# A change to a kernel

A Trainium2 kernel in raw Bass. Each change is traced through the code before it is run; then its result is given, and at the end why.

## The inputs

The reference program's inputs, by name, type and shape:

~~~text
x: float32 [16, 512, 128]
adj: float32 [512, 512]
L0_gnn_alpha_train: float32 [512]
L0_gnn_w: float32 [128, 128]
L0_gnn_d: float32 [128]
L0_gnn_fc_in_w: float32 [128, 128]
L0_gnn_fc_in_b: float32 [128]
L1_gnn_W1: float32 [128, 128]
L1_gnn_b1: float32 [128]
L1_gnn_W2: float32 [128, 128]
L1_gnn_b2: float32 [128]
~~~

## The kernel

This version passes the check below. Parts that the changes do not touch are left out, as marked.

~~~python
import numpy as np
import concourse.bass as bass
from concourse import mybir
from contextlib import ExitStack
F32 = mybir.dt.float32
ALU = mybir.AluOpType
ACT = mybir.ActivationFunctionType
AX = mybir.AxisListType
P = 128
N = 512
T = N // P
D = 128
B = 16
C = B * D
STEPS = 8
DT = 1.0 / STEPS
LEAF = 16
LEVELS = [32, 64, 128, 256, 512]
EPS = 2.0 ** -24
LN_EPS = 1e-5
TINY = 1e-34
BIG = 1024.0
CHUNKS = 24
SWEEPS = 4
SMALLEST = 1e-17
CHAIN = 4
UNROLL = 4
NEWTON = 9
INV = 7
# ... lines 30 to 54 left out
class Chain:
    def __init__(self, eng, sem):
        self.eng, self.sem, self.n = eng, sem, 0
    def __call__(self, ins):
        self.post(ins)
        self.sync()
    def post(self, ins):
        ins.then_inc(self.sem, 1)
        self.n += 1
    def sync(self):
        self.eng.wait_ge(self.sem, self.n)
    def mark(self, ins):
        self.post(ins)
        return self.n
    def wait(self, number):
        self.eng.wait_ge(self.sem, number)
    def restart(self):
        self.sync()
        self.eng.sem_clear(self.sem)
        self.n = 0
def take(eng, sem):
    eng.wait_ge(sem, 1)
    eng.sem_clear(sem)
def wide(ap, n):
    return ap.unsqueeze(2).broadcast_to([ap.shape[0], ap.shape[1], n])
def eig_gnn(nc, x, adj, alpha, w, d, fcw, fcb, W1, b1, W2, b2, consts, out, stop=99):
    ctx = ExitStack()
    with ctx:
        def sb(name, shape):
            return ctx.enter_context(nc.sbuf_tensor(name, shape, F32))
        def sem(name):
            return ctx.enter_context(nc.semaphore(name))
        ps = [ctx.enter_context(nc.psum_tensor(f"ps{i}", [P, N], F32)) for i in range(8)]
        ident = sb("ident", [P, P + 1])
        iota = sb("iota", [P, N])
        step = sb("step", [P, 2 * N])
# ... lines 91 to 96 left out
        before = sb("before", [P, T, N])
# ... lines 98 to 116 left out
        A = sb("A", [P, T, N])
        AsT = sb("AsT", [P, T, N])
        U = sb("U", [P, T, N])
        m1 = sb("m1", [P, T, N])
        m2 = sb("m2", [P, T, N])
# ... lines 122 to 124 left out
        am = sb("am", [P, N + 8])
        qrow = sb("qrow", [P, N])
        small = sb("small", [P, 64])
        NL = N // LEAF
# ... lines 129 to 148 left out
        junk = sb("junk", [P, N])
# ... lines 150 to 169 left out
        s_am = sem("s_am")
# ... lines 171 to 174 left out
        s_tv = sem("s_tv")
# ... lines 176 to 264 left out
        split = ctx.enter_context(nc.sbuf_tensor("split", [P, 4, 2 * T], BF16))
# ... lines 266 to 273 left out
        NPART = 3
# ... lines 275 to 282 left out
        def windows(b):
            wl = max(b, P)
            return [(w, wl, range(w // P, (w + wl) // P)) for w in range(0, N, wl)]
        def window(b, j):
            wl = max(b, P)
            w0 = j * P // wl * wl
            return slice(w0, w0 + wl)
        def while_leaves_left(eng, more, ready, sweep, after=None):
            left = eng.alloc_register("leaves_left")
            eng.wait_ge(ready, 1)
            eng.sem_clear(ready)
            with eng.Fori(0, CHUNKS):
                eng.reg_load(left, more[0:1, 0:1].bitcast(mybir.dt.int32))
                with eng.If_ne(left, 0):
                    with eng.Fori(0, SWEEPS):
                        sweep()
                    if after:
                        after()
                    take(eng, ready)
        XN, AL, N2, NRM, NZ, SG, BETA, DLT, NDL, H2, R2, S, NKAP, NR2, INZ, RN = (small[:, i:i + 1] for i in range(16))
        KAP, AL2, SGZ, ALZ = (small[:, i:i + 1] for i in (24, 25, 26, 27))
        pc2, nextcol, ecol, again = (c4[:, i, :] for i in (9, 10, 11, 12))
        ucol, ucol0, pcol, qc, qc2, uc2, acol, xcol, anext = (c4[:, i, :] for i in (0, 1, 2, 3, 4, 5, 6, 7, 8))
        @block.sync
        def _(sp):
            sp.dma_start(m1[:, :, :], adj.rearrange("(j p) n -> p j n", p=P)).then_inc(ld_adj, 16)
            n = 0
            for dst, name in ((ident[:, :], "c_ident"), (step[:, :], "c_step"), (iota[:, :], "c_iota"),
# ... lines 311 to 327 left out
            sp.wait_ge(s_adjfree, 2)
            sp.dma_start(m1[:, :, :], consts["c_below"].rearrange("p (a b) -> p a b", a=T)).then_inc(ld_t, 16)
            sp.dma_start(m2[:, :, :], consts["c_next"].rearrange("p (a b) -> p a b", a=T)).then_inc(ld_t, 16)
            if stop <= 2:
                sp.wait_ge(s_tri, 1)
# ... lines 333 to 354 left out
        def _(pe):
# ... lines 356 to 358 left out
            for m in range(T):
                for j in range(T):
                    last = nc.tensor.matmul(ps[0][:, m:m + 1], m1[:, j, m * P:(m + 1) * P], ones[:, 0:1],
                                            start=(j == 0), stop=(j == T - 1))
            last.then_inc(s_cs, 1)
            for m in range(T):
                for j in range(T):
                    last = nc.tensor.transpose(ps[1 + m][:, j * P:(j + 1) * P], m1[:, j, m * P:(m + 1) * P],
                                               ident[:, 0:P])
                last.then_inc(s_at, 1)
            def spread(bank, column, t=0):
                for j in range(t, T):
                    last = nc.tensor.transpose(bank[:, j * P:(j + 1) * P], column[:, j:j + 1].broadcast_to([P, P]),
                                               ident[:, 0:P])
                return last
            def spread_column(t):
                take(pe, s_col)
                spread(ps[0], acol, t).then_inc(s_row, 1)
            def spread_product(t):
                take(pe, s_p)
                spread(ps[1], pcol, t).then_inc(s_au, 1)
# ... lines 380 to 452 left out
            if stop <= 2:
                return
            def count_left():
                take(pe, s_left)
                nc.tensor.matmul(ps[0][0:1, 0:1], qs[:, 8:9], ones[0:NL, 0:1], start=True, stop=True).then_inc(s_leftp, 1)
# ... lines 458 to 464 left out
            if stop <= 3:
                return
            for li, b in enumerate(LEVELS):
                final = b == N
                pe.wait_ge(s_z1, li + 1)
                if li == 0:
                    pe.wait_ge(s_v, 16 * (NL + T))
                else:
                    pe.wait_ge(s_vn, li)
                spread(ps[0], lam)
                spread(ps[1], lanes[:, 0, :]).then_inc(s_zr, 1)
                pe.wait_ge(s_par, li + 1)
                for w0, wl, js in windows(b):
                    win = slice(w0, w0 + wl)
                    for j in js:
                        nc.tensor.matmul(ps[0][:, win], split[:, 3, j:j + 1].broadcast_to([P, P]), perm16[:, j, win],
# ... lines 481 to 490 left out
                for r in range(T):
                    win = window(b, r)
                    js = range(win.start // P, win.stop // P)
                    for j in js:
                        last = nc.tensor.matmul(ps[4 + r][:, win], Vt[:, j, r * P:(r + 1) * P], m1[:, j, win],
                                                start=(j == js[0]), stop=(j == js[-1]))
                last.then_inc(s_srt, 1)
                pe.wait_ge(s_bm, li + 1)
                for w0, wl, js in windows(b):
                    for i in js:
                        for r in js:
                            last = nc.tensor.transpose(ps[i][:, r * P:(r + 1) * P], m2[:, r, i * P:(i + 1) * P],
                                                       ident[:, 0:P])
                last.then_inc(s_btp, 1)
                pe.wait_ge(s_x, li + 1)
                for w0, wl, js in windows(b):
                    for i in js:
                        for j in js:
                            last = nc.tensor.transpose(ps[4 + i][:, j * P:(j + 1) * P], m1[:, j, i * P:(i + 1) * P],
                                                       ident[:, 0:P])
                last.then_inc(s_xtp, 1)
                pe.wait_ge(s_bt, li + 1)
                pe.wait_ge(s_xt, li + 1)
                for w0, wl, js in windows(b):
                    win = slice(w0, w0 + wl)
                    for j in js:
                        for i in js:
                            lhs, rhs = (m3, A) if final else (A, m3)
                            last = nc.tensor.matmul(ps[j][:, win], lhs[:, i, j * P:(j + 1) * P], rhs[:, i, win],
                                                    start=(i == js[0]), stop=(i == js[-1]))
                last.then_inc(s_vp, 1)
            if stop <= 4:
                return
            pe.wait_ge(s_vn, len(LEVELS))
            for grp in range(T):
# ... lines 526 to 549 left out
            for n, grp in enumerate(reversed(range(T))):
# ... lines 551 to 559 left out
                for j in range(grp, T):
                    last = nc.tensor.matmul(ps[2 + j][:, :], m2[:, grp, j * P:(j + 1) * P], WX2,
                                            start=True, stop=True)
                last.then_inc(s_q3, 1)
# ... lines 564 to 601 left out
        def _(pool):
            if stop <= 2:
                return
            z = Chain(pool, s_z)
            ts, tt = nc.gpsimd.tensor_scalar, nc.gpsimd.tensor_tensor
            nc.gpsimd.memset(zt[:, :, :], 0.0).then_inc(s_rotd, 1)
            def sweep():
                take(pool, s_rot)
                for i in range(LEAF - 2, -1, -1):
                    sn, cs = rots[:, i, 0:1], rots[:, i, 1:2]
                    z.post(ts(zt[:, 0, :], Zq[:, i + 1, :], cs, None, ALU.mult))
                    z.post(ts(zt[:, 1, :], Zq[:, i, :], sn, None, ALU.mult))
                    z.post(ts(zt[:, 2, :], Zq[:, i, :], cs, None, ALU.mult))
                    z(ts(zt[:, 3, :], Zq[:, i + 1, :], sn, None, ALU.mult))
                    z.post(tt(Zq[:, i + 1, :], zt[:, 0, :], zt[:, 1, :], ALU.add))
                    z(tt(Zq[:, i, :], zt[:, 2, :], zt[:, 3, :], ALU.subtract))
                z.restart()
                nc.gpsimd.tensor_copy(zt[:, 0, 0:1], zt[:, 1, 0:1]).then_inc(s_rotd, 1)
# ... lines 620 to 622 left out
        def _(act):
            def layernorm_scalar(done):
                for j in range(T):
                    act.wait_ge(s_lnc, done + j + 1)
                    nc.scalar.activation(m1w[:, :], hT[:, j * C:(j + 1) * C] if done else h[:, j, :],
                                         ACT.Square).then_inc(s_lnq, 1)
                    act.wait_ge(s_lnv, done + j + 1)
                    nc.scalar.activation(lnv[:, 1, :], lnv[:, 0, :], ACT.Sqrt).then_inc(s_lns, 1)
            act.wait_ge(s_dsq, 1)
            nc.scalar.activation(c4[:, 9, :], c4[:, 8, :], ACT.Sqrt).then_inc(s_sq, 1)
            def householder(t):
                take(act, s_am)
                nc.scalar.activation(junk_a[:, t * P:N], am[:, t * P:N], ACT.Square, accum_out=XN).then_inc(s_xn, 1)
                take(act, s_n2)
                nc.scalar.activation(NRM, N2, ACT.Sqrt).then_inc(s_nrm, 1)
            act.wait_ge(ld_w, 16 * 9)
            nc.scalar.activation(c4[:, 13, :], al4[:, :], ACT.Exp, scale=-1.0).then_inc(s_exp, 1)
# ... lines 640 to 649 left out
            def store_state(grp, piece):
                if piece % 4 == 3:
                    take(act, s_tb)
                    b = ((grp - 1) % 4) * 4 + piece // 4
                    nc.scalar.activation(hT[:, b * N:(b + 1) * N], ps[6 + (piece // 4) % 2][:, :],
                                         ACT.Copy).then_inc(s_et, 1)
                if piece == 15:
                    take(act, s_mb)
                    for m in range(T):
                        last = nc.scalar.activation(h[:, m, grp * N:(grp + 1) * N], ps[2 + m][:, :], ACT.Copy)
                    last.then_inc(s_eh, 1)
# ... lines 661 to 667 left out
            if stop <= 2:
                return
            def sweep():
                take(act, s_q1)
                nc.scalar.activation(qs[:, 1:2], qs[:, 0:1], ACT.Sqrt).then_inc(s_q1r, 1)
                for i in range(LEAF - 2, -1, -1):
                    take(act, s_qr)
                    nc.scalar.activation(qr[:, 1, i:i + 1], qr[:, 0, i:i + 1], ACT.Sqrt).then_inc(s_qrr, 1)
                    if i == LEAF - 8:
                        take(act, s_q2)
                        nc.scalar.activation(qs[:, 3:4], qs[:, 2:3], ACT.Sqrt).then_inc(s_q2r, 1)
            while_leaves_left(act, more_a, s_morea, sweep)
            if stop <= 3:
                return
            for li, b in enumerate(LEVELS):
                act.wait_ge(s_zzq, li + 1)
# ... lines 684 to 701 left out
            if stop <= 4:
                return
            act.wait_ge(s_utp, 1)
            for grp in range(T):
                last = nc.scalar.activation(m2[:, grp, :], ps[grp][:, :], ACT.Copy)
            last.then_inc(s_ut, 1)
            for n in range(T):
# ... lines 709 to 723 left out
        def _(dve):
# ... lines 725 to 730 left out
            dmx, dsq, dis, dd = (c4[:, i, :] for i in (8, 9, 10, 11))
            c(nc.vector.tensor_reduce(rs, m1[:, :, :], AX.X, ALU.add))
            for j in range(T):
                c.post(nc.vector.scalar_tensor_tensor(out=junk[:, j * P:(j + 1) * P], in0=m1[:, j, j * P:(j + 1) * P], scalar=1.0,
                                                 in1=ident[:, 0:P], op0=ALU.mult, op1=ALU.mult,
                                                 accum_out=dg[:, j:j + 1]))
            c.sync()
            c(nc.vector.tensor_tensor(dgv, rs, dg, ALU.subtract))
            dve.wait_ge(s_cs, 1)
            c(nc.vector.tensor_tensor(deg, ps[0][:, 0:T], dgv, ALU.add))
            c(nc.vector.tensor_scalar(pos, deg, 0.0, None, ALU.is_gt))
            nc.vector.tensor_scalar(dmx, deg, TINY, None, ALU.max).then_inc(s_dsq, 1)
            dve.wait_ge(s_sq, 1)
            c(nc.vector.reciprocal(dis, dsq))
            t4 = c4[:, 12, :]
            c(nc.vector.tensor_tensor(t4, dis, dis, ALU.mult))
# ... lines 747 to 752 left out
            for m in range(T):
                dve.wait_ge(s_at, m + 1)
                c.post(nc.vector.tensor_tensor(A[:, m, :], ps[1 + m][:, :], m1[:, m, :], ALU.add))
            c.sync()
            a4, na4 = c4[:, 14, :], c4[:, 15, :]
            dve.wait_ge(s_exp, 1)
            c(nc.vector.tensor_scalar(a4, c4[:, 13, :], 1.0, None, ALU.add))
            c(nc.vector.reciprocal(a4, a4))
            c(nc.vector.tensor_scalar(a4, a4, 0.5 * DT, None, ALU.mult))
            c(nc.vector.tensor_scalar(na4, a4, -1.0, None, ALU.mult))
            for j in range(T):
                c.post(nc.vector.tensor_scalar(m3[:, j, :], m1[:, j, :], a4[:, j:j + 1], None, ALU.mult))
            c.sync()
            for j in range(T):
                last = nc.vector.scalar_tensor_tensor(out=m3[:, j, j * P:(j + 1) * P], in0=ident[:, 0:P],
                                                      scalar=na4[:, j:j + 1], in1=m3[:, j, j * P:(j + 1) * P],
                                                      op0=ALU.mult, op1=ALU.add)
            last.then_inc(s_as, 1)
            dve.wait_ge(s_as, 1)
            nc.vector.tensor_copy(junk[:, 0:1], ones[:, 0:1]).then_inc(s_adjfree, 2)
            dve.wait_ge(ld_w, 16 * 9)
            c(nc.vector.tensor_scalar(dcol[:, :], dcol[:, :], 0.0, 1.0, ALU.max, ALU.min))
            dve.wait_ge(s_wt, 1)
            c.post(nc.vector.tensor_copy(wT[:, :], ps[6][:, 0:P]))
            c.post(nc.vector.tensor_copy(fcwT[:, :], ps[6][:, P:2 * P]))
            c.post(nc.vector.tensor_scalar(dtI[:, :], ident[:, 0:P], DT, None, ALU.mult))
            c(nc.vector.tensor_scalar(Wp[:, :], ident[:, 0:P], 1.0 - DT, None, ALU.mult))
            nc.vector.tensor_scalar(wTd[:, :], wT[:, :], dcol[:, 0:1], None, ALU.mult).then_inc(s_wt2, 1)
            dve.wait_ge(s_we, 1)
            nc.vector.scalar_tensor_tensor(out=Wp[:, :], in0=ps[7][:, 0:P], scalar=DT, in1=Wp[:, :],
                                           op0=ALU.mult, op1=ALU.add).then_inc(s_wp, 1)
            dve.wait_ge(s_dr, 1)
            for j in range(T):
                c(nc.vector.scalar_tensor_tensor(out=A[:, j, :], in0=A[:, j, :], scalar=dis[:, j:j + 1],
                                                 in1=ps[0][:, :], op0=ALU.mult, op1=ALU.mult))
                c(nc.vector.tensor_scalar(A[:, j, :], A[:, j, :], -0.5, None, ALU.mult))
                c(nc.vector.scalar_tensor_tensor(out=A[:, j, j * P:(j + 1) * P], in0=ident[:, 0:P],
                                                 scalar=dd[:, j:j + 1], in1=A[:, j, j * P:(j + 1) * P],
                                                 op0=ALU.mult, op1=ALU.add))
            for n in range(B):
                j, grp = n % T, n // T
                dve.wait_ge(s_h0, n + 1)
                nc.vector.tensor_tensor(h[:, j, grp * N:(grp + 1) * N].rearrange("p (b d) -> p b d", b=4),
                                        ps[2 + n % 4][:, :].rearrange("p (b d) -> p b d", b=4),
                                        fcb_r[:, :].unsqueeze(1).broadcast_to([P, 4, D]), ALU.add).then_inc(s_he0, 1)
            nc.vector.tensor_copy(junk[:, 0:1], ones[:, 0:1]).then_inc(s_eh, 1)
            dve.wait_ge(ld_t, 32)
            h_ = Chain(dve, s_tv)
            stt, ts, tt = nc.vector.scalar_tensor_tensor, nc.vector.tensor_scalar, nc.vector.tensor_tensor
            column = lambda tab, t, k: tab[:, t:T, bass.ds(k, 1)].rearrange("p j o -> p (j o)")
            def householder(w0, kk, last=False):
                t = w0 // P
                k = w0 + kk
                nk = k if last else k + 1
                w = slice(w0, N)
                on = slice(t, T)
                def product(j):
                    if j < T:
                        h_.post(stt(out=m3[:, j, w], in0=A[:, j, w], scalar=1.0, in1=am[:, w],
                                    op0=ALU.mult, op1=ALU.mult, accum_out=xcol[:, j:j + 1]))
                def update_p(j):
                    if j < T:
                        h_.post(stt(out=A[:, j, w], in0=ps[1][:, w], scalar=uc2[:, j:j + 1], in1=A[:, j, w],
                                    op0=ALU.mult, op1=ALU.add))
                take(dve, s_row)
                tt(am[:, w], ps[0][:, w], step[:, bass.ds(N - 2 - kk, N - w0)], ALU.mult).then_inc(s_am, 1)
                h_.post(nc.vector.tensor_copy(AL, ps[0][:, bass.ds(nk, 1)]))
                h_.post(nc.vector.tensor_copy(drow[:, bass.ds(k, 1)], ps[0][:, bass.ds(k, 1)]))
                h_(tt(ucol0[:, on], acol[:, on], column(m1, t, k), ALU.mult))
                h_.post(ts(AL2, AL, AL, TINY, ALU.mult, ALU.max))
                h_.post(ts(SG, AL, 0.0, 0.5, ALU.is_ge, ALU.subtract))
                h_.post(nc.vector.tensor_copy(nextcol[:, on], column(A, t, nk)))
                h_.post(nc.vector.tensor_copy(ecol[:, on], column(m2, t, k)))
                take(dve, s_xn)
                h_.sync()
                tt(N2, AL2, XN, ALU.add).then_inc(s_n2, 1)
                product(t)
                product(t + 1)
                h_.post(stt(out=SGZ, in0=XN, scalar=0.0, in1=SG, op0=ALU.is_gt, op1=ALU.mult))
                h_.post(stt(out=ALZ, in0=XN, scalar=0.0, in1=AL, op0=ALU.is_gt, op1=ALU.mult))
                h_.post(ts(INZ, XN, 0.0, None, ALU.is_equal))
                take(dve, s_nrm)
                h_.post(nc.vector.reciprocal(RN, NRM))
                product(t + 2)
                h_.sync()
                h_.post(stt(out=RN, in0=RN, scalar=N2, in1=NRM, op0=ALU.mult, op1=ALU.add))
                product(t + 3)
                h_.sync()
                h_.post(stt(out=NDL, in0=SGZ, scalar=RN, in1=ALZ, op0=ALU.mult, op1=ALU.add))
                h_(ts(BETA, SGZ, RN, -1.0, ALU.mult, ALU.mult))
                stt(out=pcol[:, on], in0=nextcol[:, on], scalar=NDL, in1=xcol[:, on],
                    op0=ALU.mult, op1=ALU.add).then_inc(s_p, 1)
                h_.post(stt(out=H2, in0=BETA, scalar=NDL, in1=INZ, op0=ALU.mult, op1=ALU.subtract))
                h_(stt(out=ucol[:, on], in0=ecol[:, on], scalar=NDL, in1=ucol0[:, on], op0=ALU.mult, op1=ALU.add))
                h_.post(nc.vector.reciprocal(NR2, H2))
                h_.post(nc.vector.tensor_copy(am[:, bass.ds(k + 1, 1)], NDL))
                h_(stt(out=again[:, on], in0=nextcol[:, on], scalar=NDL, in1=xcol[:, on], op0=ALU.mult, op1=ALU.add))
                h_.post(ts(uc2[:, on], ucol[:, on], NR2, None, ALU.mult))
                h_.post(ts(pc2[:, on], again[:, on], NR2, None, ALU.mult))
                h_.post(tt(erow[:, bass.ds(k, 1)], AL, NDL, ALU.subtract))
                h_.post(nc.vector.tensor_copy(column(U, t, k), ucol[:, on]))
                take(dve, s_au)
                h_.sync()
                if last:
                    return
                h_.post(stt(out=junk[:, w], in0=ps[1][:, w], scalar=1.0, in1=am[:, w],
                            op0=ALU.mult, op1=ALU.mult, accum_out=S))
                h_(stt(out=anext[:, on], in0=uc2[:, on], scalar=ps[1][:, bass.ds(k + 1, 1)],
                       in1=nextcol[:, on], op0=ALU.mult, op1=ALU.add))
                h_.post(tt(KAP, S, NR2, ALU.mult))
                update_p(t + 1)
                update_p(t + 2)
                h_.sync()
                h_.post(stt(out=qc2[:, on], in0=uc2[:, on], scalar=KAP, in1=pc2[:, on], op0=ALU.mult, op1=ALU.add))
                update_p(t + 3)
                h_.sync()
                stt(out=acol[:, on], in0=qc2[:, on], scalar=NDL, in1=anext[:, on],
                    op0=ALU.mult, op1=ALU.add).then_inc(s_col, 1)
                update_p(t)
                h_.sync()
                for j in range(t, T):
                    h_.post(stt(out=A[:, j, w], in0=am[:, w], scalar=qc2[:, j:j + 1], in1=A[:, j, w],
                                op0=ALU.mult, op1=ALU.add))
                h_.sync()
            h_(nc.vector.tensor_copy(anext, column(A, 0, 0)))
            h_.restart()
            nc.vector.tensor_copy(acol, anext).then_inc(s_col, 1)
            for w0 in range(0, N, P // 2):
                if w0 % P:
                    h_(nc.vector.memset(am[:, w0 - P // 2:w0], 0.0))
                    h_.restart()
                final = w0 == N - P // 2
                with dve.Fori(0, P // 2 - (UNROLL if final else 0), UNROLL) as kk:
                    for n in range(UNROLL):
                        householder(w0, kk + n)
                    h_.restart()
            for n in range(UNROLL):
                householder(w0, P // 2 - UNROLL + n, n == UNROLL - 1)
            h_(nc.vector.memset(erow[:, N - 1:N + 2], 0.0))
            nc.vector.tensor_copy(junk[:, 0:1], ones[:, 0:1]).then_inc(s_tri, 1)
            if stop <= 2:
                return
            ln = Chain(dve, s_ln)
            per_batch = lambda ap: ap.rearrange("p (b d) -> p b d", b=B)
            def layernorm(j, done, a, b, centred, result):
                mean, var, sd = lnv[:, 2, :], lnv[:, 0, :], lnv[:, 1, :]
                if b is not None:
                    ln(nc.vector.tensor_tensor(centred, a, b, ALU.add))
                ln(nc.vector.tensor_reduce(mean, per_batch(centred), AX.X, ALU.add))
                ln(nc.vector.tensor_scalar(mean, mean, 1.0 / D, None, ALU.mult))
                nc.vector.tensor_tensor(per_batch(centred), per_batch(centred), wide(mean, D),
                                        ALU.subtract).then_inc(s_lnc, 1)
                dve.wait_ge(s_lnc, done + j + 1)
                dve.wait_ge(s_lnq, done + j + 1)
                ln(nc.vector.tensor_reduce(var, per_batch(m1w), AX.X, ALU.add))
                nc.vector.tensor_scalar(var, var, 1.0 / D, LN_EPS, ALU.mult, ALU.add).then_inc(s_lnv, 1)
                dve.wait_ge(s_lns, done + j + 1)
                ln(nc.vector.reciprocal(lnv[:, 3, :], sd))
                return nc.vector.tensor_tensor(per_batch(result), per_batch(centred), wide(lnv[:, 3, :], D), ALU.mult)
            dve.wait_ge(s_eh, 1)
            for j in range(T):
                ln(layernorm(j, 0, xs[:, j, :], h[:, j, :], h[:, j, :], xs[:, j, :]))
            q = Chain(dve, s_q)
            def magnitude(out, x):
                return nc.vector.scalar_tensor_tensor(out=out, in0=x, scalar=-1.0, in1=x, op0=ALU.mult, op1=ALU.max)
            U32 = mybir.dt.uint32
            R = NL
            nc.vector.memset(Vt[:, :, :], 0.0).then_inc(s_vz, 1)
            ae, dleaf, eleaf = m3[:, 0, :], m3[:, 1, :], m3[:, 2, :]
# ... lines 922 to 930 left out
            d0, e0 = qw[:, 0, :], qw[:, 1, :]
            q(nc.vector.tensor_tensor(junk[0:R, :], dleaf[0:R, :], leafsel[0:R, :], ALU.mult))
            q(nc.vector.tensor_reduce(d0, lane(junk[0:R, :]), AX.X, ALU.add))
            q(nc.vector.tensor_tensor(junk[0:R, :], eleaf[0:R, :], leafsel[0:R, :], ALU.mult))
            q(nc.vector.tensor_reduce(e0, lane(junk[0:R, :]), AX.X, ALU.add))
            q(nc.vector.tensor_scalar(d0, d0, 1.0, None, ALU.add))
            S1 = lambda i: qs[:, i:i + 1]
            LEFT, REV, FWD, RF = S1(8), S1(9), S1(10), S1(11)
# ... lines 939 to 941 left out
            D_, E_ = Dq[:, 0:LEAF], Eq[:, 0:LEAF]
# ... lines 943 to 953 left out
            W_ = lambda i: qw[:, i, :]
# ... lines 955 to 957 left out
            V_ = lambda i: qr[:, i, 0:LEAF]
            at = lambda tab, i: qr[:, tab, i:i + 1]
            X, ROOT, RI, U_, NSG, MAG, TT, FF, PP, GT, BM, GG, EM, SE, INJ, ER = range(16)
# ... lines 961 to 974 left out
            def picked(acc, arr, onehot, scratch):
                q.post(stt(out=scratch, in0=arr, scalar=1.0, in1=onehot, op0=ALU.mult, op1=ALU.mult, accum_out=acc))
            DL, DM, EL, DL1, DIF, E4, MLD, SG1, SG2, DEN, TWO, NTWO, MR = (S1(i) for i in range(12, 25))
            G0 = S1(25)
# ... lines 979 to 981 left out
            def two_by_two(n, slot):
                if (n, slot) == (0, 0):
                    q.post(nc.vector.reciprocal(RR, S1(1)))
                elif (n, slot) == (0, 1):
                    q.post(tt(SMM, DL, DL1, ALU.add))
# ... lines 987 to 990 left out
                elif (n, slot) == (1, 1):
                    q.post(ts(S1S, SMM, 0.0, 2.0, ALU.is_ge, ALU.mult))
                elif (n, slot) == (1, 2):
                    q.post(ts(S2S, DF, 0.0, 2.0, ALU.is_ge, ALU.mult))
                elif (n, slot) == (2, 0):
                    q.post(ts(RT, RT, 0.5, None, ALU.mult))
# ... lines 997 to 1022 left out
                elif (n, slot) == (6, 0):
                    ts(S1(2), HN, TINY, None, ALU.max).then_inc(s_q2, 1)
                elif (n, slot) == (6, 1):
                    q.post(tt(RZ, RZ, RT1, ALU.add))
                elif (n, slot) == (6, 2):
                    q.post(ts(SC, CS, 0.0, 2.0, ALU.is_ge, ALU.mult))
                elif (n, slot) == (6, 3):
                    q.post(ts(ST2, TB, 0.0, 2.0, ALU.is_lt, ALU.mult))
                elif (n, slot) == (7, 0):
                    take(dve, s_q2r)
                    q.post(nc.vector.reciprocal(RH, S1(3)))
                elif (n, slot) == (7, 1):
                    q.post(nc.vector.reciprocal(RZ, RZ))
                elif (n, slot) == (7, 2):
                    q.post(ts(SC, SC, -1.0, None, ALU.add))
# ... lines 1038 to 1047 left out
                elif (n, slot) == (9, 0):
                    q.post(nc.vector.reciprocal(HI, HN))
                elif (n, slot) == (9, 1):
                    q.post(stt(out=SCD, in0=SCD, scalar=BG, in1=ST2, op0=ALU.mult, op1=ALU.add))
# ... lines 1052 to 1081 left out
            def rotation(i):
                G, Fi, Bi = at(GG, i), qfb[:, i, 0:1], qfb[:, i, 1:2]
                stt(out=at(X, i), in0=G, scalar=G, in1=at(FF, i), op0=ALU.mult, op1=ALU.add).then_inc(s_qr, 1)
                q.post(ts(at(NSG, i), G, 0.0, 0.5, ALU.is_ge, ALU.subtract))
                ready = q.mark(magnitude(at(MAG, i), G))
                q.post(ts(qpair[:, DOT, i, 1:2], Bi, 2.0, None, ALU.mult))
                q.wait(ready)
                gt = q.mark(tt(at(GT, i + 1), Dq[:, i + 1:i + 2], at(PP, i + 2), ALU.subtract) if i < LEAF - 2 else
                            nc.vector.tensor_copy(at(GT, i + 1), Dq[:, i + 1:i + 2]))
                q.post(ts(qpair[:, NUM, i, 0:1], Fi, at(NSG, i), -1.0, ALU.mult, ALU.mult))
                num = q.mark(ts(qpair[:, NUM, i, 1:2], at(MAG, i), SMALLEST, -0.5, ALU.max, ALU.mult))
                q.wait(gt)
                q.post(tt(qpair[:, DOT, i, 0:1], Dq[:, i:i + 1], at(GT, i + 1), ALU.subtract))
                n = LEAF - 2 - i
                take(dve, s_qrr)
                inverse = q.mark(nc.vector.reciprocal(at(RI, i), at(ROOT, i)))
                two_by_two(n, 0)
                q.wait(inverse)
                q.post(ts(pr(WU, i), pr(NUM, i), at(RI, i), None, ALU.mult))
                step1 = q.mark(ts(at(U_, i), at(X, i), at(RI, i), at(RI, i), ALU.mult, ALU.mult))
                two_by_two(n, 1)
                q.wait(step1)
                turn = q.mark(stt(out=qraw[:, i, :], in0=at(U_, i).broadcast_to([R, 2]), scalar=3.0, in1=pr(WU, i),
                                  op0=ALU.subtract, op1=ALU.mult))
                two_by_two(n, 2)
                q.wait(turn)
                SIN, COS = qraw[:, i, 0:1], qraw[:, i, 1:2]
                dot = q.mark(stt(out=pr(JUNK, i), in0=qraw[:, i, :], scalar=1.0, in1=pr(DOT, i),
                                 op0=ALU.mult, op1=ALU.mult, accum_out=at(TT, i)))
                if i:
                    fb = q.mark(stt(out=qfb[:, i - 1, :], in0=qraw[:, i, :], scalar=at(EM, i - 1),
                                    in1=at(SE, i - 1).broadcast_to([R, 2]), op0=ALU.mult, op1=ALU.add))
                    q.wait(dot)
                    q.post(stt(out=at(GG, i - 1), in0=COS, scalar=at(TT, i), in1=at(BM, i), op0=ALU.mult, op1=ALU.subtract))
                    q.wait(fb)
                    ready = q.mark(ts(at(FF, i - 1), qfb[:, i - 1, 0:1], qfb[:, i - 1, 0:1], TINY, ALU.mult, ALU.max))
                    q.post(ts(at(PP, i + 1), SIN, at(TT, i), None, ALU.mult))
                    if i > 1:
                        q.post(tt(at(BM, i - 1), qfb[:, i - 1, 1:2], at(INJ, i - 2), ALU.subtract))
                    two_by_two(n, 3)
                    q.wait(ready)
                else:
                    q.wait(dot)
                    q.post(stt(out=at(ER, 0), in0=COS, scalar=at(TT, i), in1=Bi, op0=ALU.mult, op1=ALU.subtract))
                    q(ts(at(PP, i + 1), SIN, at(TT, i), None, ALU.mult))
            def sweep():
# ... lines 1128 to 1132 left out
                q(stt(out=lrow, in0=sm, scalar=0.0, in1=rit, op0=ALU.is_equal, op1=ALU.mult))
                q.post(nc.vector.tensor_reduce(LEFT, lrow, AX.X, ALU.max))
                q.post(stt(out=E_, in0=sm, scalar=0.0, in1=E_, op0=ALU.is_equal, op1=ALU.mult))
                q(tt(mrow, sm, rit, ALU.mult))
# ... lines 1137 to 1140 left out
                ohm, start = OHM[:, 0:LEAF], OHM[:, 1:LEAF + 1]
                q.post(nc.vector.tensor_reduce(MR, cand, AX.X, ALU.max))
                picked(DL, D_, ohl, W_(14))
                picked(EL, E_, ohl, W_(15))
                picked(DL1, Dq[:, 1:LEAF + 1], ohl, W_(16))
                q.sync()
                q.post(tt(DIF, DL1, DL, ALU.subtract))
                q.post(ts(E4, EL, EL, 4.0, ALU.mult, ALU.mult))
                q.post(ts(SG2, EL, 0.0, 2.0, ALU.is_ge, ALU.mult))
                q.post(ts(ohm, rit, MR, None, ALU.is_equal))
                q.post(stt(out=actm, in0=rit, scalar=MR, in1=W_(13), op0=ALU.is_gt, op1=ALU.mult))
                q(ts(NTWO, LEFT, MR, 1.0, ALU.subtract, ALU.not_equal))
                q.post(stt(out=S1(0), in0=DIF, scalar=DIF, in1=E4, op0=ALU.mult, op1=ALU.add))
                q(tt(SG1, DIF, EL, ALU.mult))
                ts(S1(0), S1(0), TINY, None, ALU.max).then_inc(s_q1, 1)
                q.post(ts(SG1, SG1, 0.0, 2.0, ALU.is_ge, ALU.mult))
                q.post(ts(SG2, SG2, -1.0, None, ALU.add))
                picked(DM, D_, ohm, W_(17))
                q.post(ts(actm, actm, NTWO, None, ALU.mult))
                q.post(ts(TWO, NTWO, -1.0, 1.0, ALU.mult, ALU.add))
                q.sync()
                q.post(stt(out=SG1, in0=SG1, scalar=-1.0, in1=SG2, op0=ALU.add, op1=ALU.mult))
                q.post(tt(MLD, DM, DL, ALU.subtract))
# ... lines 1164 to 1167 left out
                q(stt(out=DEN, in0=S1(1), scalar=SG1, in1=DIF, op0=ALU.mult, op1=ALU.add))
                q.post(nc.vector.reciprocal(DEN, DEN))
                q.post(tt(V_(SE), W_(18), E_, ALU.mult))
                q(ts(E4, E4, 0.5, None, ALU.mult))
# ... lines 1172 to 1177 left out
                q.post(tt(at(BM, top), at(SE, top), at(INJ, top - 1), ALU.subtract))
                q(ts(at(FF, top), at(SE, top), at(SE, top), TINY, ALU.mult, ALU.max))
                for i in range(top, -1, -1):
                    rotation(i)
# ... lines 1182 to 1196 left out
            def count_left():
                nc.vector.tensor_copy(S1(62), S1(61)).then_inc(s_left, 1)
                take(dve, s_leftp)
                nc.vector.tensor_copy(more_a[:, :], ps[0][0:1, 0:1]).then_inc(s_morea, 1)
                nc.vector.tensor_copy(more_g[:, :], ps[0][0:1, 0:1]).then_inc(s_moreg, 1)
                nc.vector.tensor_copy(more_p[:, :], ps[0][0:1, 0:1]).then_inc(s_morep, 1)
                nc.vector.tensor_copy(more_d[:, :], ps[0][0:1, 0:1]).then_inc(s_mored, 1)
            while_leaves_left(dve, more_d, s_mored, sweep, count_left)
            ts(lamq[:, :], D_, 1.0, None, ALU.subtract).then_inc(s_leaf, 1)
            if stop <= 3:
                return
            g = Chain(dve, s_m)
            L = lambda i: lanes[:, i, :]
# ... lines 1210 to 1213 left out
            def own_value(dst, src):
                for j in range(T):
                    g.post(stt(out=junk[:, j * P:(j + 1) * P], in0=src[:, j * P:(j + 1) * P], scalar=1.0,
                               in1=ident[:, 0:P], op0=ALU.mult, op1=ALU.mult, accum_out=dst[:, j:j + 1]))
                g.sync()
            sg, ae2, u = qrow, am[:, 0:N], U_row
            ORG = small[:, 20:21]
            OWN, LOWOWN, OWNPEN = own_m[:, 0, :], own_m[:, 1, :], own_m[:, 2, :]
            g.post(ts(sg[:, :], erow[:, 0:N], 0.0, 2.0, ALU.is_ge, ALU.mult))
            g(magnitude(ae2, erow[:, 0:N]))
            g(nc.vector.tensor_reduce(small[:, 21:22], ae2, AX.X, ALU.max))
            g(ts(junk[:, :], drow[:, :], 1.0, None, ALU.add))
            g(nc.vector.tensor_reduce(small[:, 22:23], junk[:, :], AX.X, ALU.max, apply_absolute_value=True))
            g(tt(ORG, small[:, 21:22], small[:, 22:23], ALU.max))
            g.post(ts(sg[:, :], sg[:, :], -1.0, None, ALU.add))
            g.post(ts(ae2, ae2, 2.0, None, ALU.mult))
            for i in range(15):
                g.post(nc.vector.memset(rows[i], 0.0))
            g.sync()
            g(nc.vector.memset(rows[7][:, N + 1:N + 2], 1.0))
            dve.wait_ge(s_v, 16 * (NL + T))
            for li, b in enumerate(LEVELS):
# ... lines 1236 to 1245 left out
                for j in range(T):
                    win = window(b, j)
                    g.post(stt(out=m3[:, j, win], in0=Vt[:, j, win], scalar=0.5 ** 0.5, in1=u[:, win],
                               op0=ALU.mult, op1=ALU.mult, accum_out=z4[:, j:j + 1]))
                g.sync()
                nc.vector.tensor_copy(small[:, 23:24], small[:, 22:23]).then_inc(s_z1, 1)
                dve.wait_ge(s_zr, li + 1)
# ... lines 1253 to 1256 left out
                g(nc.vector.tensor_copy(zr, ps[1][:, :]))
                g.post(nc.vector.tensor_reduce(bl, each(az), AX.X, ALU.max, apply_absolute_value=True))
                g(nc.vector.tensor_reduce(bz, each(zr), AX.X, ALU.max, apply_absolute_value=True))
                g(stt(out=tol, in0=bz, scalar=ORG, in1=bl, op0=ALU.mult, op1=ALU.max))
                g(ts(tol, tol, 8 * EPS, None, ALU.mult))
                g.post(tt(tol2, tol, tol, ALU.mult))
# ... lines 1263 to 1271 left out
                for j in range(T):
                    win = window(b, j)
                    if b < P:
                        g.post(stt(out=m3[:, j, win], in0=keyr[:, win], scalar=key4[:, j:j + 1], in1=own[:, li, :],
                                   op0=ALU.is_lt, op1=ALU.mult, accum_out=r1[:, j:j + 1]))
                    else:
                        g.post(ts(m3[:, j, win], keyr[:, win], key4[:, j:j + 1], None, ALU.is_lt, ALU.add,
                                  accum_out=r1[:, j:j + 1]))
                    g.post(stt(out=m2[:, j, win], in0=keyr[:, win], scalar=key4[:, j:j + 1],
                               in1=LOWOWN if b < P else before[:, j, win],
                               op0=ALU.is_equal, op1=ALU.mult, accum_out=r2[:, j:j + 1]))
                g.sync()
                g(tt(pos4, r1, r2, ALU.add))
                g(tt(pos4, pos4, base4[:, li, :], ALU.add))
                for j in range(T):
                    win = window(b, j)
                    g.post(ts(m1[:, j, win], iota[:, win], pos4[:, j:j + 1], None, ALU.is_equal))
                    g.post(ts(perm16[:, j, win], iota[:, win], pos4[:, j:j + 1], None, ALU.is_equal))
                zl, rest = lanes[:, 5:7, :].rearrange("p a t -> p (a t)"), lanes[:, 7:9, :].rearrange("p a t -> p (a t)")
# ... lines 1291 to 1296 left out
                g.post(nc.vector.tensor_copy(split[:, 2, :], rest))
                g(ts(split[:, 3, 0:T], key4, BIG / 2, None, ALU.is_ge))
                nc.vector.tensor_copy(small[:, 23:24], small[:, 22:23]).then_inc(s_par, 1)
                dve.wait_ge(s_sr, li + 1)
                zs, ds, z2, zz, w, fl, cc, pv, tau = (row(i) for i in (0, 1, 2, 4, 5, 6, 7, 8, 9))
                t1, t2, dp, rz, kp = (row(i) for i in (10, 11, 12, 13, 14))
                g.post(nc.vector.tensor_copy(zs, ps[2][:, :]))
                g.post(nc.vector.tensor_copy(ds, ps[3][:, :]))
                g(ts(kp, ps[0][:, :], 0.5, None, ALU.is_lt))
                g.post(nc.vector.tensor_copy(pv, kp))
                g(tt(z2, zs, zs, ALU.mult))
                g.post(nc.vector.memset(pv[:, 0::b], 0.0))
                g(ts(z2, z2, TINY, None, ALU.max))
                zd = row(3)
                g.post(tt(zd, z2, ds, ALU.mult))
                g.post(nc.vector.tensor_copy(zz, z2))
                g.post(nc.vector.tensor_copy(dp, ds))
                g.sync()
                for n in range(CHAIN + 1):
                    if n:
                        g.post(nc.vector.tensor_tensor_scan(zz, fl, z2, 0.0, ALU.mult, ALU.add))
                        g(nc.vector.tensor_tensor_scan(w, fl, zd, 0.0, ALU.mult, ALU.add))
                        g(nc.vector.reciprocal(rz, zz))
                        g(tt(t1, w, rz, ALU.mult))
                        g(tt(t1, t1, ds, ALU.subtract))
                        g(tt(t1, t1, fl, ALU.mult))
                        g(tt(dp, t1, ds, ALU.add))
                    if n == CHAIN:
                        break
# ... lines 1326 to 1411 left out
                def shifted(origin):
                    g(stt(out=far, in0=nact, scalar=-BIG / 3, in1=origin, op0=ALU.mult, op1=ALU.add))
                    for j in range(T):
                        win = window(b, j)
                        g.post(stt(out=Dm[:, j, :], in0=dall[:, win], scalar=far[:, j:j + 1], in1=pen[:, win],
                                   op0=ALU.subtract, op1=ALU.add))
                    g.sync()
# ... lines 1419 to 1487 left out
                g.sync()
                ts(L(29), sum1, TINY, None, ALU.max).then_inc(s_xq, 1)
                dve.wait_ge(s_xs, li + 1)
                g(nc.vector.reciprocal(sum2, L(30)))
# ... lines 1492 to 1553 left out
_INS = ["x", "adj", "L0_gnn_alpha_train", "L0_gnn_w", "L0_gnn_d", "L0_gnn_fc_in_w", "L0_gnn_fc_in_b",
        "L1_gnn_W1", "L1_gnn_b1", "L1_gnn_W2", "L1_gnn_b2"]
STOP = 99
def kernel(**inputs):
# ... lines 1558 to 1561 left out
    for name in _INS:
        a = np.ascontiguousarray(inputs[name])
        arrays[f"in_{name}"] = a
        args.append(nc.dram_tensor(f"in_{name}", a.shape, mybir.dt.from_np(a.dtype), kind="ExternalInput").ap())
    for name, table in shape_constants().items():
        a = np.ascontiguousarray(table, dtype=np.float32)
        arrays[name] = a
        consts[name] = nc.dram_tensor(name, a.shape, F32, kind="ExternalInput").ap()
    out = nc.dram_tensor("out_0", (B, N, D), F32, kind="ExternalOutput").ap()
# ... lines 1571 to 1574 left out
~~~

## The check

Each version is built for the chip and then run in the instruction-level simulator with its race detector on. The run must end, and the outputs must be finite and agree with the reference within bounds. A version can fail by a data race, a semaphore race, a deadlock, NaN or inf, wrong values, a read of memory that it has not written, or a refusal by the build. The simulator fills memory that was never written with NaN and refuses most reads of bytes that still belong to an earlier tile.

## Change 1, to the kernel above

~~~diff
--- before.py
+++ after.py
@@ -806,6 +806,7 @@
                 nk = k if last else k + 1
                 w = slice(w0, N)
                 on = slice(t, T)
+                busy = T - t > 2
                 def product(j):
                     if j < T:
                         h_.post(stt(out=m3[:, j, w], in0=A[:, j, w], scalar=1.0, in1=am[:, w],
@@ -814,66 +815,91 @@
                     if j < T:
                         h_.post(stt(out=A[:, j, w], in0=ps[1][:, w], scalar=uc2[:, j:j + 1], in1=A[:, j, w],
                                     op0=ALU.mult, op1=ALU.add))
+                    return h_.n
                 take(dve, s_row)
-                tt(am[:, w], ps[0][:, w], step[:, bass.ds(N - 2 - kk, N - w0)], ALU.mult).then_inc(s_am, 1)
-                h_.post(nc.vector.tensor_copy(AL, ps[0][:, bass.ds(nk, 1)]))
+                if not busy:
+                    h_.sync()
+                    tt(am[:, w], ps[0][:, w], step[:, bass.ds(N - 2 - kk, N - w0)], ALU.mult).then_inc(s_am, 1)
+                has_al = h_.mark(nc.vector.tensor_copy(AL, ps[0][:, bass.ds(nk, 1)]))
+                u_used = has_al - 1
                 h_.post(nc.vector.tensor_copy(drow[:, bass.ds(k, 1)], ps[0][:, bass.ds(k, 1)]))
-                h_(tt(ucol0[:, on], acol[:, on], column(m1, t, k), ALU.mult))
-                h_.post(ts(AL2, AL, AL, TINY, ALU.mult, ALU.max))
+                if busy:
+                    if u_used:
+                        h_.wait(u_used)
+                    has_x = h_.mark(tt(am[:, w], ps[0][:, w], step[:, bass.ds(N - 2 - kk, N - w0)], ALU.mult))
+                h_.post(tt(ucol0[:, on], acol[:, on], column(m1, t, k), ALU.mult))
+                h_.wait(has_al)
+                has_al2 = h_.mark(ts(AL2, AL, AL, TINY, ALU.mult, ALU.max))
                 h_.post(ts(SG, AL, 0.0, 0.5, ALU.is_ge, ALU.subtract))
                 h_.post(nc.vector.tensor_copy(nextcol[:, on], column(A, t, nk)))
-                h_.post(nc.vector.tensor_copy(ecol[:, on], column(m2, t, k)))
+                if busy:
+                    h_.wait(has_x)
+                    nc.vector.tensor_copy(ecol[:, on], column(m2, t, k)).then_inc(s_am, 1)
+                    product(t)
+                    product(t + 1)
+                else:
+                    h_.post(nc.vector.tensor_copy(ecol[:, on], column(m2, t, k)))
                 take(dve, s_xn)
-                h_.sync()
+                h_.wait(has_al2)
                 tt(N2, AL2, XN, ALU.add).then_inc(s_n2, 1)
-                product(t)
-                product(t + 1)
+                if busy:
+                    product(t + 2)
+                else:
+                    product(t)
+                    product(t + 1)
                 h_.post(stt(out=SGZ, in0=XN, scalar=0.0, in1=SG, op0=ALU.is_gt, op1=ALU.mult))
                 h_.post(stt(out=ALZ, in0=XN, scalar=0.0, in1=AL, op0=ALU.is_gt, op1=ALU.mult))
                 h_.post(ts(INZ, XN, 0.0, None, ALU.is_equal))
                 take(dve, s_nrm)
-                h_.post(nc.vector.reciprocal(RN, NRM))
-                product(t + 2)
-                h_.sync()
-                h_.post(stt(out=RN, in0=RN, scalar=N2, in1=NRM, op0=ALU.mult, op1=ALU.add))
+                inverse = h_.mark(nc.vector.reciprocal(RN, NRM))
                 product(t + 3)
-                h_.sync()
-                h_.post(stt(out=NDL, in0=SGZ, scalar=RN, in1=ALZ, op0=ALU.mult, op1=ALU.add))
-                h_(ts(BETA, SGZ, RN, -1.0, ALU.mult, ALU.mult))
+                h_.wait(inverse)
+                h_(stt(out=RN, in0=RN, scalar=N2, in1=NRM, op0=ALU.mult, op1=ALU.add))
+                has_u1 = h_.mark(stt(out=NDL, in0=SGZ, scalar=RN, in1=ALZ, op0=ALU.mult, op1=ALU.add))
+                has_beta = h_.mark(ts(BETA, SGZ, RN, -1.0, ALU.mult, ALU.mult))
+                h_.wait(has_u1)
                 stt(out=pcol[:, on], in0=nextcol[:, on], scalar=NDL, in1=xcol[:, on],
                     op0=ALU.mult, op1=ALU.add).then_inc(s_p, 1)
-                h_.post(stt(out=H2, in0=BETA, scalar=NDL, in1=INZ, op0=ALU.mult, op1=ALU.subtract))
-                h_(stt(out=ucol[:, on], in0=ecol[:, on], scalar=NDL, in1=ucol0[:, on], op0=ALU.mult, op1=ALU.add))
-                h_.post(nc.vector.reciprocal(NR2, H2))
-                h_.post(nc.vector.tensor_copy(am[:, bass.ds(k + 1, 1)], NDL))
-                h_(stt(out=again[:, on], in0=nextcol[:, on], scalar=NDL, in1=xcol[:, on], op0=ALU.mult, op1=ALU.add))
+                h_.wait(has_beta)
+                has_h = h_.mark(stt(out=H2, in0=BETA, scalar=NDL, in1=INZ, op0=ALU.mult, op1=ALU.subtract))
+                has_u = h_.mark(stt(out=ucol[:, on], in0=ecol[:, on], scalar=NDL, in1=ucol0[:, on],
+                                    op0=ALU.mult, op1=ALU.add))
+                h_.wait(has_h)
+                has_h = h_.mark(nc.vector.reciprocal(NR2, H2))
+                h_.post(stt(out=again[:, on], in0=nextcol[:, on], scalar=NDL, in1=xcol[:, on],
+                            op0=ALU.mult, op1=ALU.add))
+                has_p = h_.mark(nc.vector.tensor_copy(am[:, bass.ds(k + 1, 1)], NDL))
+                h_.wait(has_h)
                 h_.post(ts(uc2[:, on], ucol[:, on], NR2, None, ALU.mult))
-                h_.post(ts(pc2[:, on], again[:, on], NR2, None, ALU.mult))
+                h_.wait(has_p)
+                has_uc2 = h_.mark(ts(pc2[:, on], again[:, on], NR2, None, ALU.mult))
                 h_.post(tt(erow[:, bass.ds(k, 1)], AL, NDL, ALU.subtract))
                 h_.post(nc.vector.tensor_copy(column(U, t, k), ucol[:, on]))
                 take(dve, s_au)
-                h_.sync()
                 if last:
+                    h_.sync()
                     return
-                h_.post(stt(out=junk[:, w], in0=ps[1][:, w], scalar=1.0, in1=am[:, w],
-                            op0=ALU.mult, op1=ALU.mult, accum_out=S))
-                h_(stt(out=anext[:, on], in0=uc2[:, on], scalar=ps[1][:, bass.ds(k + 1, 1)],
-                       in1=nextcol[:, on], op0=ALU.mult, op1=ALU.add))
-                h_.post(tt(KAP, S, NR2, ALU.mult))
+                has_s = h_.mark(stt(out=junk[:, w], in0=ps[1][:, w], scalar=1.0, in1=am[:, w],
+                                    op0=ALU.mult, op1=ALU.mult, accum_out=S))
+                h_.wait(has_uc2)
+                has_next = h_.mark(stt(out=anext[:, on], in0=uc2[:, on], scalar=ps[1][:, bass.ds(k + 1, 1)],
+                                       in1=nextcol[:, on], op0=ALU.mult, op1=ALU.add))
+                h_.wait(has_s)
+                has_kappa = h_.mark(tt(KAP, S, NR2, ALU.mult))
                 update_p(t + 1)
                 update_p(t + 2)
-                h_.sync()
-                h_.post(stt(out=qc2[:, on], in0=uc2[:, on], scalar=KAP, in1=pc2[:, on], op0=ALU.mult, op1=ALU.add))
+                h_.wait(has_kappa)
+                has_q = h_.mark(stt(out=qc2[:, on], in0=uc2[:, on], scalar=KAP, in1=pc2[:, on],
+                                    op0=ALU.mult, op1=ALU.add))
                 update_p(t + 3)
-                h_.sync()
+                h_.wait(has_q)
                 stt(out=acol[:, on], in0=qc2[:, on], scalar=NDL, in1=anext[:, on],
                     op0=ALU.mult, op1=ALU.add).then_inc(s_col, 1)
-                update_p(t)
-                h_.sync()
-                for j in range(t, T):
+                last_p = update_p(t)
+                for j in (*range(t + 1, T), t):
+                    h_.wait(last_p if j == t else last_p - 1)
                     h_.post(stt(out=A[:, j, w], in0=am[:, w], scalar=qc2[:, j:j + 1], in1=A[:, j, w],
                                 op0=ALU.mult, op1=ALU.add))
-                h_.sync()
             h_(nc.vector.tensor_copy(anext, column(A, 0, 0)))
             h_.restart()
             nc.vector.tensor_copy(acol, anext).then_inc(s_col, 1)
~~~

### Trace

1. Hunks in order.
   - `busy = T - t > 2` splits blocks: t=0,1 busy, t=2,3 not busy.
   - `update_p` returns `h_.n`.
   - Head: when busy, the `am` write moves after `AL` and `drow`, and `s_am` moves to the `ecol` copy. When not busy, a sync is added and `am` keeps `s_am`. `AL2` gets the mark `has_al2`.
   - Products move, and the wait before `N2` narrows from `h_.sync()` to `h_.wait(has_al2)`.
   - The `RN`, `NDL`, `BETA`, `H2`, `ucol`, `NR2`, `again`, `uc2`, `pc2` waits become numbered.
   - Tail: `S`, `anext`, `KAP`, `qc2`, `acol`, and the `A` updates in order t+1..T-1, t. The closing sync is dropped.

2. Numbers across the Fori. Each loop body ends in `h_.restart()`, so the first unrolled call starts at n=0. Busy: `has_al`=1, `u_used`=0, no wait; restart has already drained. The second call has `u_used` equal to every post of the first call, and `h_.wait(u_used)` precedes the `am` write. The not-busy first call waits for 0, which is already met. The last four calls sit outside the loop and keep counting, with traced numbers that match. Every increment of `s_tv` comes from the vector engine, and a wait for n needs all of the first n increments. No clear is unordered.

3. Dropped tail sync, busy. The next call's `AL` and `drow` copies can run beside the last `A` updates. Those updates touch `A`, `am` and `qc2`; the copies touch `ps[0]`, `small` and `drow`. The earlier `erow` read of `AL` lies below `has_s`, already waited. `am`, `nextcol` (which reads `A`) and the products follow `h_.wait(u_used)`. This place is ordered. Not busy: `h_.sync()` comes before everything but the take.

4. Busy head, t=0, first call: `AL`=1, `drow`=2, `am`=3 (`has_x`), `ucol0`=4, `AL2`=5, `SG`=6, `nextcol`=7, then `ecol` with `s_am`. `h_.wait(has_x)` precedes `ecol` and `product(t)`, so `am` has landed for both engines. ScalarE takes `s_am`, produces `XN`, raises `s_xn`, and the vector engine takes it. Can `SGZ` read `SG` early? `h_.wait(has_al2)` reaches only 5. However, `ecol` is behind `SG` in a strict FIFO, and the round trip through `s_am` and `s_xn` follows its completion. The kernel relies on the same last-instruction completion for `s_as`, where only the last of four writes of `m3` signals. In the busy form this path orders 6 before `SGZ`.

5. Not-busy head, t=2, w0=256, kk=0, first call: after the sync, `am` signals `s_am` at once. Then `AL`=1, `drow`=2, `ucol0`=3, wait 1, `AL2`=4, `SG`=5, `nextcol`=6, `ecol`=7. `take(dve, s_xn)` depends on ScalarE, which needs only the `am` write, issued before `SG`. `h_.wait(has_al2)` waits for 4. Then `N2`, `product(2)`=8, `product(3)`=9, and `SGZ`=10 with `in1=SG`.
   Does any line make 5 visible before 10? The removed `h_.sync()` waited for all seven. The new wait stops at 4, the two products are plain posts, and `s_n2` is not waited for by this engine until `take(dve, s_nrm)`, after `SGZ`. No semaphore path covers the write of `SG`. It is a same-engine read-after-write with no wait.

6. Weight of that pair. The Trainium skill's VectorE page, in its DRAIN section, states that the drain does not make a same-engine read-after-write safe; it also records one intervening op as removing the measured staleness. Here five instructions intervene, so stale data on silicon is unlikely, and values should stay right. A detector that builds order from semaphores sees two accesses to the `SG` column that nothing orders. The printed passing code puts a wait in each comparable place, for example `q.wait(ready)` before the reader of `at(MAG, i)`, with a post in between.

7. The other reads of this part. `ALZ` reads `AL`=1, covered by 4. `RN` uses `NRM`, `N2` (through `s_n2` and `s_nrm`) and `inverse`. `h_(stt(out=RN...))` then drains everything, including `SGZ`, `ALZ`, `INZ`, `xcol`, `nextcol` and the not-busy `ecol`. `NDL` is waited by `has_u1`, and `BETA` by `has_beta`.

8. Middle. `NR2` waits for `H2`. `uc2` waits for the new `has_h`, above `ucol`. `has_p` is the `am[k+1]` copy, above `again`, so `pc2` reads settled data and `S` reads a settled `am`. `has_uc2` actually marks `pc2`, which is one above `uc2`, so `anext` and every `update_p` are covered. Overwriting `am[k+1]` follows the products because of the `RN` drain.

9. Tail. `KAP` follows `has_s`; `qc2` follows `has_kappa`, which lies above `pc2`; `acol` follows `has_q`, above `has_next`. `last_p - 1` covers every `update_p` except t, and `j == t` waits for `last_p`. For t=3 the range is only t itself. The matrix engine rewrites `ps[0]` after `s_col` while the vector engine reads `ps[1]`, a different bank; it rewrites `ps[1]` only after the next `s_p`, issued beyond the next call's waits. No bank clash appears.

10. Operand kinds are unchanged and no buffer grows. Omitted lines of other routines do not bear on `SG`.

11. Weighing: no deadlock, no missing write, no semaphore misuse. The one unclosed place is `SG` at number 5 against `SGZ` in blocks t=2 and t=3, present on every schedule because program text alone sets it. The forecast is a data race report. The remaining doubt is whether the detector credits queue order over five intervening instructions.

Verdict before the run: it fails with a data race (chance of passing: 30 in 100).

### Result

The version failed with a data race.

~~~text
RaceCondition: Single-core race (core 0)
READ(small) without proper synchronization with prior op WRITE(small) which is DVE instruction #10705, but this READ is only synchronized with DVE instructions through #10704.
Prior Instruction I-8766 : DVE TensorScalarPtr out=[dt.float32@small_set+5:[[64, 128], [1, 1]]] in=[dt.float32@small_set+1:[[64, 128], [1, 1]], 0, 0.5] op0=AluOpType.is_ge reverse0=False op1=AluOpType.subtract reverse1=False apply_transpose=False is_tensor_scalar_addr=False is_scalar_tensor_tensor=False is_tensor_tensor_scan=False negate_second_output=False  update:S[s_tv]++1
Current Instruction I-8783 : DVE TensorScalarPtr out=[dt.float32@small_set+26:[[64, 128], [1, 1]]] in=[dt.float32@small_set:[[64, 128], [1, 1]], 0, dt.float32@small_set+5:[[64, 128], [1, 1]]] op0=AluOpType.is_gt reverse0=False op1=AluOpType.mult reverse1=False apply_transpose=False is_tensor_scalar_addr=False is_scalar_tensor_tensor=True is_tensor_tensor_scan=False negate_second_output=False  update:S[s_tv]++1
~~~

## Trying a fix

Step 5 found it: #10705 is the write of `SG` (`small_set+5`), #10704 is `AL2`, where `h_.wait(has_al2)` stops, and the reader of `small_set+26` is `SGZ`. A repair needs a wait on the number of `SG` before `SGZ`; no other printed place shows the slip.

~~~diff
--- before.py
+++ after.py
@@ -831,5 +831,5 @@
                 h_.wait(has_al)
                 has_al2 = h_.mark(ts(AL2, AL, AL, TINY, ALU.mult, ALU.max))
-                h_.post(ts(SG, AL, 0.0, 0.5, ALU.is_ge, ALU.subtract))
+                has_sg = h_.mark(ts(SG, AL, 0.0, 0.5, ALU.is_ge, ALU.subtract))
                 h_.post(nc.vector.tensor_copy(nextcol[:, on], column(A, t, nk)))
                 if busy:
@@ -848,4 +848,5 @@
                     product(t)
                     product(t + 1)
+                h_.wait(has_sg)
                 h_.post(stt(out=SGZ, in0=XN, scalar=0.0, in1=SG, op0=ALU.is_gt, op1=ALU.mult))
                 h_.post(stt(out=ALZ, in0=XN, scalar=0.0, in1=AL, op0=ALU.is_gt, op1=ALU.mult))
~~~

`mark` posts exactly as before, so no number shifts, and `h_.wait(has_sg)` asks only for increments already issued on the same engine, so it cannot deadlock. `SGZ` then sees `SG` in every block. `nextcol` and `ecol` of the not-busy form stay open until `take(dve, s_nrm)`, ahead of their readers. The remaining risk is a later race hidden by this early stop, though the tail waits all trace as covered. Chance of passing: 89 in 100.

The patched version passed the check.

The run confirms that the wait on `SG` was all the check still asked for; the patched version was not run on a chip. The patch cures the fault: `SGZ` now waits for the write in the not-busy calls. In busy calls the wait is already met, because the `s_am` path covers `SG`, so it could stand in the not-busy branch alone. The not-busy form gives up only the chance for `SGZ` to issue before `SG` completes.

## Why change 1 failed

The message bears out the rule: a read on the same engine needs a wait or an explicit drain that covers the write. Before the change the full `h_.sync()` ahead of `N2` gave that in every block. The Trainium skill's VectorE page agrees that the drain is no fence, but it records one intervening op as removing the measured staleness. Several intervene here, so likely only the checker objects.

The trace in hindsight. The forecast was right, and step 5 decided it; its count holds on a recount. The result settles the doubt of steps 6 and 11: the checker gives no credit for five intervening instructions. Five is the count for block t=2; in block t=3, which step 11 also names, `product(t + 1)` posts nothing and four intervene. Step 4's claim that the `s_am` path orders `SG` in busy calls fits the large instruction number, since an unordered busy call would likely have been reported in the first column. The later places in steps 7 to 9 stand unchanged in the patched version, which passed, and that supports their closing. Step 5's order and numbers on the vector engine rest on printed lines alone. Step 2's claim that only the vector engine increments `s_tv`, step 9's order of the matrix engine's work and step 10's remark on other routines also lean on left-out lines.

To carry over. When a full sync becomes a wait on one numbered instruction, list every later instruction that reads or overwrites what the instructions posted after that number write, or overwrites what they read, and do it separately for each branch that places the cross-engine signal differently.
